# A change to a kernel

A Trainium2 kernel in raw Bass. Each change is traced through the code before it is run; then its result is given, and at the end why.

## The inputs

The reference program's inputs, by name, type and shape:

~~~text
x: float32 [16, 56, 128]
ctx_1024: float32 [16, 1500, 128]
mask_BxSxS2_if1: int32 [16, 56, 1500]
g_xattn: float32 [1]
g_ffn: float32 [1]
L0_xattn_qw: float32 [128, 128]
L0_xattn_qb: float32 [128]
L0_xattn_kw: float32 [128, 128]
L0_xattn_kb: float32 [128]
L0_xattn_vw: float32 [128, 128]
L0_xattn_vb: float32 [128]
L0_xattn_ow: float32 [128, 128]
L0_xattn_ob: float32 [128]
L0_ffn_gate_w: float32 [128, 8]
L0_ffn_bias: float32 [8]
L0_ffn_up_w: float32 [8, 128, 512]
L0_ffn_up_b: float32 [8, 512]
L0_ffn_down_w: float32 [8, 512, 128]
L0_ffn_down_b: float32 [8, 128]
L0_ffn_sw_up: float32 [128, 512]
L0_ffn_sb_up: float32 [512]
L0_ffn_sw_down: float32 [512, 128]
L0_ffn_sb_down: float32 [128]
~~~

## The kernel

This version passes the check below. Parts that the changes do not touch are left out, as marked.

~~~python
from contextlib import ExitStack
import numpy as np
import concourse.bass as bass
from concourse import mybir
ALU = mybir.AluOpType
ACT = mybir.ActivationFunctionType
F32 = mybir.dt.float32
F16 = mybir.dt.float16
I32 = mybir.dt.int32
AX = mybir.AxisListType
P = 128
B, S, D, H = 16, 56, 128, 16
DH = D // H
NK = 1500
HK = NK // 2
KT = 12
KLAST = NK - (KT - 1) * P
PAIRS = H // 2
# ... lines 19 to 22 left out
MROW = 64
ONEROW = 96
QSPLIT = ONEROW - MROW
NR = S + 1
ROWS = MROW + NR
NCH = 3
CH = 512
NB = 3
VW = DH + 1
CG = 4
CW = 32
# ... lines 34 to 36 left out
BIG = 32768.0
# ... lines 38 to 49 left out
def constants():
    row = np.arange(P)
    group, lane = row // CW, row % CW
    own = (lane[:, None] // VW == np.arange(HG)).astype(np.float32)
    first = group * CW
    den = np.stack([np.where(lane < HG * VW, first + lane // VW * VW, first), first])
    spread = (row[:, None, None] == den[None]).astype(np.float32)
    skip = np.insert(np.eye(S, dtype=np.float32), QSPLIT, 0.0, axis=0)
    mask_row = np.zeros((P, S), np.float32)
    for h in range(2):
        mask_row[MROW * h:MROW * h + NR] = skip
    halves = np.zeros((P, 2, S), np.float16)
    for h in range(2):
        halves[CW * h:CW * h + CW, h] = 1
        halves[MROW:MROW + NR, h] = skip.astype(np.float16) * np.float16(BIG)
    rank = np.tile(np.arange(E, 0, -1, dtype=np.float32), (P, TT))
    return {
        "c_f32": np.concatenate([np.eye(P, dtype=np.float32), spread.reshape(P, 2 * P), own], axis=1),
        "c_rows": mask_row,
        "c_ident_h": np.eye(QW, dtype=np.float16),
# ... lines 70 to 72 left out
def flamingo_kernel(nc, d, out):
    with ExitStack() as ctx:
        def sb(name, shape, dt=F32):
            return ctx.enter_context(nc.sbuf_tensor(name, shape, dt))
        def sem(name):
            return ctx.enter_context(nc.semaphore(name))
        c_f32 = sb("c_f32", [P, P + 2 * P + HG])
        ident = c_f32[:, 0:P]
        spread = c_f32[:, P:3 * P].rearrange("p (r m) -> p r m", r=2)
        own = c_f32[:, 3 * P:3 * P + HG]
# ... lines 83 to 93 stand in the diff
        warm = sb("warm", [P, 1])
        mask_raw = sb("mask_raw", [P, HK], I32)
        mask_abs = sb("mask_abs", [P, 1])
        any_row = sb("any_row", [P, S], F16)
        any_key = sb("any_key", [P, 2, S], F16)
        mask_add = sb("mask_add", [P, HK], F16)
# ... lines 100 to 105 stand in the diff
        qrs = sb("qrs", [P, NB, PAIRS, 2, S], F16)
        v_ext = sb("v_ext", [P, NB, KT, VPAD])
        own_pv = sb("own_pv", [P, HG, S])
        sums = sb("sums", [P, 2, S])
        max_part = sb("max_part", [QW, PAIRS, NCH])
        neg_max = sb("neg_max", [QW, PAIRS], F16)
        probs = sb("probs", [P, 4, HQ])
# ... lines 113 to 130 left out
        lnT = xnT = ctxT[:, NB - 1, 0:TOK]
        q_hi, q_lo = [probs[:, x, 0:TOK // 2].bitcast(F16) for x in range(2)]
# ... lines 133 to 139 left out
        spent = [keys[:, u, :, :].rearrange("p a k -> p (a k)") for u in range(NB)]
# ... lines 141 to 145 left out
        down_b = k_raw[0:1, 0:NE * D]
        bias_p, bias_lo = k_hi[0:2, 0:NE * D], k_lo[0:1, 0:NE * D]
        hid_raw = [probs[:, i, :] for i in range(3)]
        ring = ctx.enter_context(nc.psum_tensor("ring", [P, 3, 512], F32))
        st = ctx.enter_context(nc.psum_tensor("st", [P, 2, 2, 512], F32))
        pv = ctx.enter_context(nc.psum_tensor("pv", [P, 512], F32))
        pv_own = pv[:, 0:HG * S].rearrange("p (i q) -> p i q", i=HG)
        pv_last = pv[:, HG * S:(HG + 1) * S]
# ... lines 154 to 160 stand in the diff
        k_made k_raw_stored k_hi_made k_lo_made v_made v_stored
        scored max_read max_merged max_turned max_copied
        st_made exps_done pv_done masked pv_read sums_done spread_made recip_done attn_stored
        ffn_consts bias_loaded bias_scaled bias_hi_done bias_lo_done bias_moved
        gates_tanh projected x1_done ffn_stats ffn_step ffn_ln_done xn_turned xn_copied
        gate_made score_raw score_done route_step route_done
# ... lines 167 to 170 left out
        ctx_loaded = [sem(f"s_ctx_loaded{u}") for u in range(NB)]
        mask_placed = [sem(f"s_mask_placed{u}") for u in range(NB)]
        keys_placed = [sem(f"s_keys_placed{u}") for u in range(NB)]
        up_loaded = [sem(f"s_up_loaded{u}") for u in range(2)]
        down_loaded = [sem(f"s_down_loaded{u}") for u in range(2)]
        block = ctx.enter_context(nc.Block())
        def turn(k, u):
            return k - u + 2
        def buf(b, off):
# ... lines 180 to 185 stand in the diff
            return not isinstance(k, int) or 0 <= k + off < B
        def tile_keys(j):
            return P if j < KT - 1 else KLAST
        def chunk(c):
            return slice(c * CH, min((c + 1) * CH, NK))
        def width(c):
# ... lines 192 to 195 left out
        S_STEPS = [[m for m, place in enumerate(S_ORDER) if place[0] == j] for j in range(KT)]
        SCORES = PAIRS * NCH
        K_STEPS, ANY_STEP, V_STEPS, ATTN_STEP, TURN_STEP = (0, 1, 2), 3, (4, 5, 6), 8, 11
        NORM_STEP, RECIP_STEP = 1, 8
        def sp_load_ctx(sp, k, u):
            sp.dma_start(ctxT[:, u, :], d["ctx"][bass.ds(k, 1), :, :].rearrange("b d k -> d (b k)"))\
                .then_inc(ctx_loaded[u], 16)
# ... lines 203 to 208 stand in the diff
                sp.wait_ge(s["v_made"], NCH * (k + 1))
# ... lines 210 to 226 stand in the diff
                        .then_inc(keys_placed[w], 16)
        def pe_k(pe, b, c):
            k, u, t = b
            w = buf(b, 2)
            if c == 0:
                pe.wait_ge(ctx_loaded[w], 16 * (lap(b, 2) + 1))
                if has(k, -2):
                    pe.wait_ge(s["recip_done"], k - 1)
                elif not known(k, 0):
                    pe.wait_ge(s["v_stored"], NCH * (k + 1))
                elif not known(k, -1):
                    pe.wait_ge(s["any_done"], 1)
            elif not known(k, -1):
                pe.wait_ge(s["k_raw_stored"], NCH * (k + 1) + c)
            nc.tensor.matmul((first_k[c] if known(k, -1) else misc)[:, 0:width(c)], w_qkv[:, 1, :], ctxT[:, w, chunk(c)],
                             start=True, stop=True).then_inc(s["k_made"], 1)
        def pe_any(pe, b):
            k, u, t = b
            if not known(k, -1):
                pe.wait_ge(s["k_raw_stored"], NCH * (k + 2))
            pe.wait_ge(s["any_row_done"], k + 3)
            nc.tensor.matmul(misc[:, 0:S], ones_h[:, :], any_row[:, :], start=True, stop=True)\
                .then_inc(s["any_spread"], 1)
        def pe_attn(pe, b):
            k, u, t = b
            if has(k, 1):
                pe.wait_ge(s["v_stored"], NCH * (k + 2))
# ... lines 254 to 260 left out
        def pe_v(pe, b, c, half):
            k, u, t = b
            if c == 0 and not half:
                if has(k, 2):
# ... lines 265 to 267 left out
            elif not half:
                pe.wait_ge(s["v_stored"], NCH * (k + 1) + c)
            for i in range(2 * half, 2 * half + 2):
                j = 4 * c + i
                m = tile_keys(j)
                mm = nc.tensor.matmul(misc[0:m, i * P:(i + 1) * P], ctxT[:, buf(b, 1), j * P:j * P + m],
                                      w_qkv[:, 2, :], start=True, stop=True)
            if half:
                mm.then_inc(s["v_made"], 1)
        def pe_score(pe, b, m):
            k, u, t = b
            w = buf(b, 1)
# ... lines 280 to 286 stand in the diff
            elif not known(k, 0):
                pe.wait_ge(s["max_copied"], k + 1)
            nc.tensor.matmul(ring[0:QW, m % 2, 0:width(c)], qrs[0:ROWS, w, p, :, :].rearrange("r h q -> r (h q)"),
                             keys[0:ROWS, w, p, chunk(c)], start=True, stop=True).then_inc(s["scored"], 1)
        def pe_max_row(pe, b):
            k, u, t = b
            pe.wait_ge(s["max_merged"], k + 2)
            for p in range(PAIRS):
                mm = nc.tensor.matmul(ring[ONEROW:ONEROW + 1, p // 4, QW * (p % 4):QW * (p % 4 + 1)],
                                      neg_max[:, p:p + 1], ident_h[:, :], start=True, stop=True)
            mm.then_inc(s["max_turned"], 1)
        def pe_scores_t(pe, b, j):
# ... lines 299 to 302 left out
            if j >= 2 or not known(k, 1):
                pe.wait_ge(s["exps_done"], KT * k + j - 1)
            for p in range(PAIRS):
                mm = nc.tensor.matmul(st[0:m, j % 2, p // 4, QW * (p % 4):QW * (p % 4 + 1)],
                                      keys[0:ROWS, u, p, j * P:j * P + m],
                                      qrs[0:ROWS, u, p, :, :].rearrange("r h q -> r (h q)"),
                                      start=True, stop=True)
            mm.then_inc(s["st_made"], 1)
        def pe_pv(pe, b, j):
            k, u, t = b
            m = tile_keys(j)
            pe.wait_ge(s["exps_done"], KT * k + j + 1)
            if j == 0:
                pe.wait_ge(s["v_stored"], NCH * (k + 1))
                if not known(k, 1):
                    pe.wait_ge(s["pv_read"], 2 * k)
            first = [(g, 0) for g in range(CG)] + [(g, 1) for g in range(CG)]
            for g, last in first if j == 0 else PV_ORDER:
                rows = slice(CW * g, CW * (g + 1))
                h, n = (WIDE + g, 1) if last else (HG * g, HG)
                mm = nc.tensor.matmul(pv[rows, last * HG * S:last * HG * S + n * S],
                                      v_ext[0:m, u, j, VW * h:VW * h + CW],
                                      probs[0:m, j % 4, S * h:S * (h + n)],
                                      start=(j == 0 and not last), stop=(j == KT - 1), skip_group_check=True)
# ... lines 327 to 329 left out
        def pe_pv_pair(pe, b, j):
            k, u, t = b
            if j % 2 and j > LAG and has(k, 0):
                for i in (j - LAG - 1, j - LAG):
                    pe_pv(pe, b, i)
            if j == LAG - 1 and has(k, -1):
                for i in range(KT - LAG, KT):
                    pe_pv(pe, (k - 1, buf(b, -1), None), i)
        def pe_slot(pe, b, j, x):
            if has(b[0], 1):
# ... lines 340 to 348 left out
            if (k, j) == (B - 1, 8):
                pe.wait_ge(s["max_copied"], B)
                pe_turn_xn(pe, GROUPS[0])
            if (k, j) == (B - 1, 9):
                pe_turn_xn(pe, GROUPS[1])
        def pe_unit(pe, b):
# ... lines 355 to 361 stand in the diff
                    pe_scores_t(pe, b, j)
                pe_slot(pe, b, j, 1)
                if k >= B - 2:
                    pe_ready_tiles(pe, k, j)
                if j == ANY_STEP and has(k, 2):
                    pe_any(pe, b)
                if j == ATTN_STEP and has(k, -1):
                    pe_attn(pe, b)
                if j in V_STEPS:
                    if has(k, 1):
                        pe_v(pe, b, V_STEPS.index(j), 0)
                    pe_slot(pe, b, j, 2)
                    if has(k, 1):
                        pe_v(pe, b, V_STEPS.index(j), 1)
                pe_slot(pe, b, j, 3)
                pe_pv_pair(pe, b, j)
                pe_slot(pe, b, j, 4)
                if j == TURN_STEP and has(k, 1):
                    pe_max_row(pe, b)
# ... lines 381 to 388 stand in the diff
            k, u, t = b
            act.wait_ge(s["v_made"], NCH * (k + 1) + c + 1)
            if not known(k, 2):
                act.wait_ge(s["pv_done"], KT * (k - 1))
            src = misc[:, :].rearrange("p (i h w) -> p i h w", i=4, w=DH)
            dst = v_ext[:, buf(b, 1), 4 * c:4 * c + 4, 0:H * VW].rearrange("p i (h w) -> p i h w", w=VW)
            full = 4 if c < NCH - 1 else 3
            op = nc.scalar.activation(dst[:, 0:full, :, 1:VW], src[:, 0:full, :, :], ACT.Copy)
            if c == NCH - 1:
                op = nc.scalar.activation(dst[0:KLAST, 3, :, 1:VW], src[0:KLAST, 3, :, :], ACT.Copy)
            op.then_inc(s["v_stored"], 1)
        def act_max_row(act, b):
            k, u, t = b
            act.wait_ge(s["max_turned"], k + 2)
            nc.scalar.activation(qrs[ONEROW:ONEROW + 1, buf(b, 1), :, :, :]
                                 .rearrange("r (x p) h q -> r x (p h q)", x=2),
                                 ring[ONEROW:ONEROW + 1, 0:2, 0:4 * QW], ACT.Copy).then_inc(s["max_copied"], 1)
        def act_exp(act, b, j):
            k, u, t = b
            m = tile_keys(j)
            act.wait_ge(s["st_made"], KT * k + j + 1)
            if j >= 4 or not known(k, 1):
                act.wait_ge(s["pv_done"], KT * k + j - 3)
            nc.scalar.activation(probs[0:m, j % 4, :].rearrange("p (h c) -> p h c", h=2),
                                 st[0:m, j % 2, :, 0:HQ // 2], ACT.Exp).then_inc(s["exps_done"], 1)
        def act_unit(act, b):
            k, u, t = b
            for j in range(KT):
                if j in K_STEPS and has(k, 2):
                    act_k(act, b, K_STEPS.index(j))
                if has(k, 0):
                    act_exp(act, b, j)
                if j in V_STEPS and has(k, 1):
                    act_v(act, b, V_STEPS.index(j))
                if j == TURN_STEP and has(k, 1):
                    act_max_row(act, b)
# ... lines 425 to 433 stand in the diff
            dve.wait_ge(s["mask_abs_done"], k + 3)
            if not known(k, -1):
                dve.wait_ge(s["any_spread"], k + 2)
            nc.vector.tensor_scalar(any_row[:, :], c_rows[:, :], mask_abs[:, 0:1], 0.0,
                                    ALU.mult, ALU.is_gt).then_inc(s["any_row_done"], 1)
        def dve_any(dve, b):
            k, u, t = b
            dve.wait_ge(s["any_spread"], k + 3)
            if not known(k, -1):
                dve.wait_ge(s["qrs_made"], k + 2)
            nc.vector.scalar_tensor_tensor(out=any_key[:, :, :], in0=misc[:, 0:S].unsqueeze(1).to_broadcast([P, 2, S]),
                                           scalar=1.0, in1=halves[:, :, :], op0=ALU.min,
                                           op1=ALU.mult).then_inc(s["any_done"], 1)
        def dve_max(dve, b, m):
            k, u, t = b
            c, p = divmod(m, PAIRS)
            dve.wait_ge(s["scored"], SCORES * (k + 1) + m + 1)
            nc.vector.tensor_reduce(max_part[:, p, c:c + 1], ring[0:QW, m % 2, 0:width(c)], AX.X,
                                    ALU.max).then_inc(s["max_read"], 1)
        def dve_merge_max(dve, b):
            k, u, t = b
            dve.wait_ge(s["max_read"], SCORES * (k + 2))
            if not known(k, 0):
                dve.wait_ge(s["max_turned"], k + 1)
            nc.vector.tensor_reduce(neg_max[:, :], max_part[:, :, :], AX.X, ALU.max,
                                    negate=True).then_inc(s["max_merged"], 1)
        def dve_norm(dve, b):
            k, u, t = b
            dve.wait_ge(s["pv_done"], KT * k)
            if not known(k, 2):
                dve.wait_ge(s["attn_stored"], k - 1)
            nc.vector.tensor_tensor(own_pv[:, :, :], pv_own, own.unsqueeze(2).to_broadcast([P, HG, S]),
                                    ALU.mult).then_inc(s["pv_read"], 1)
            nc.vector.tensor_copy(sums[:, 1, :], pv_last).then_inc(s["pv_read"], 1)
            dve.wait_ge(s["pv_read"], 2 * k)
            nc.vector.tensor_reduce(sums[:, 0, :], own_pv[:, :, :].rearrange("p i q -> p q i"), AX.X,
                                    ALU.add).then_inc(s["sums_done"], 1)
# ... lines 471 to 486 left out
        def dve_unit(dve, b):
            k, u, t = b
            if known(k, 0):
                dve_mask(dve, b)
            for j in range(KT):
                if j == ANY_STEP and has(k, 1):
                    dve_max(dve, b, S_STEPS[j][0])
                if j == ANY_STEP and has(k, 2):
                    dve_any(dve, b)
                for m in S_STEPS[j][j == ANY_STEP:] if has(k, 1) else ():
                    dve_max(dve, b, m)
                if j == NORM_STEP and has(k, -1):
# ... lines 499 to 501 left out
                if j == RECIP_STEP and has(k, -1):
                    dve_recip(dve, b)
                if j == TURN_STEP - 1 and has(k, 1):
                    dve_merge_max(dve, b)
            if has(k, 3):
                dve_mask(dve, (k + 1, buf(b, 1), lap(b, 1)))
# ... lines 508 to 511 left out
        def pool_keys(pool, b, c):
            k, u, t = b
            pool.wait_ge(s["k_raw_stored"], NCH * (k + 1) + c + 1)
            if c == 0 and not known(k, -1):
                pool.wait_ge(keys_placed[buf(b, 1)], 64 * (lap(b, 1) + 1))
            nc.gpsimd.tensor_tensor(k_hi[:, chunk(c)], k_raw[:, chunk(c)], zero[:, :].to_broadcast([P, width(c)]),
                                    ALU.add).then_inc(s["k_hi_made"], 1)
            pool.wait_ge(s["k_hi_made"], NCH * (k + 2) + c + 1)
            nc.gpsimd.tensor_tensor(k_lo[:, chunk(c)], k_raw[:, chunk(c)], k_hi[:, chunk(c)],
                                    ALU.subtract).then_inc(s["k_lo_made"], 1)
        def pool_queries(pool, b):
            k, u, t = b
            pool.wait_ge(s["any_done"], k + 3)
            if not known(k, 1):
                pool.wait_ge(s["st_made"], KT * k)
            nc.gpsimd.tensor_tensor(qrs[0:ROWS, buf(b, 2), :, :, :],
                                    queries[:, :, k + 2:k + 3, :].to_broadcast([ROWS, PAIRS, 2, S]),
                                    any_key[0:ROWS, :, :].unsqueeze(1).to_broadcast([ROWS, PAIRS, 2, S]),
                                    ALU.mult).then_inc(s["qrs_made"], 1)
        def pool_attn(pool, b):
            k, u, t = b
            pool.wait_ge(s["recip_done"], k)
            nc.gpsimd.tensor_tensor(attn[:, :, bass.ds((k - 1) * S, S)], sums[:, :, :], recip[:, :, :],
                                    ALU.mult).then_inc(s["attn_stored"], 1)
        def pool_unit(pool, b):
            k, u, t = b
            if has(k, 2):
                for c in range(NCH):
# ... lines 540 to 548 left out
            if has(k, -1):
                pool_attn(pool, b)
        FIRST = (-2, -2 % NB, -2 // NB)
        def units(eng, unit, setup={}, first=-1):
            for k in range(first, B):
                if k in setup:
                    setup[k]()
                unit(eng, (k, k % NB, k // NB))
# ... lines 557 to 583 left out
        def dve_x1(dve, g, mix):
# ... lines 585 to 588 left out
            nc.vector.scalar_tensor_tensor(out=x_tok[:, t0:t1, :].rearrange("p t d -> p (t d)"),
                                           in0=mix, scalar=tanh_g[:, 0:1],
                                           in1=x_tok[:, t0:t1, :].rearrange("p t d -> p (t d)"), op0=ALU.mult,
                                           op1=ALU.add).then_inc(s["x1_done"], 1)
# ... lines 593 to 598 left out
        def dve_x1_norm(dve, t0, t1, steps):
            v, y, z = ln_var_eps[:, t0:t1], ln_rstd[:, t0:t1], ln_tmp[:, t0:t1]
            dve.wait_ge(s["ffn_stats"], 2 * t1)
            nc.vector.tensor_scalar(v, ln_mv[:, t0:t1, 1:2].rearrange("p t o -> p (t o)"), EPS, None,
                                    ALU.add).then_inc(s["ffn_step"], 1)
            dve.wait_ge(s["ffn_step"], steps + 1)
            nc.vector.tensor_scalar(z.bitcast(I32), v.bitcast(I32), 1, None,
                                    ALU.logical_shift_right).then_inc(s["ffn_step"], 1)
            dve.wait_ge(s["ffn_step"], steps + 2)
            nc.vector.tensor_scalar(y.bitcast(I32), z.bitcast(I32), -1.0, RSQRT_SEED, ALU.mult,
                                    ALU.add).then_inc(s["ffn_step"], 1)
            for i in range(3):
                dve.wait_ge(s["ffn_step"], steps + 3 * i + 3)
                nc.vector.scalar_tensor_tensor(out=z, in0=y, scalar=-0.5, in1=y, op0=ALU.mult,
                                               op1=ALU.mult).then_inc(s["ffn_step"], 1)
                dve.wait_ge(s["ffn_step"], steps + 3 * i + 4)
                nc.vector.tensor_tensor(z, z, v, ALU.mult).then_inc(s["ffn_step"], 1)
                dve.wait_ge(s["ffn_step"], steps + 3 * i + 5)
                nc.vector.scalar_tensor_tensor(out=y, in0=z, scalar=1.5, in1=y, op0=ALU.add,
                                               op1=ALU.mult).then_inc(s["ffn_step"], 1)
            dve.wait_ge(s["ffn_step"], steps + NORM_OPS)
            for t in range(t0, t1):
                nc.vector.tensor_scalar(xn[:, t, :], x_tok[:, t, :], ln_mv[:, t, 0:1], ln_rstd[:, t:t + 1],
                                        ALU.subtract, ALU.mult).then_inc(s["ffn_ln_done"], 1)
# ... lines 623 to 639 left out
        def pool_split(pool, e):
            up, down = up_w[:, e % 2, :], down_w[:, e % 2, :, :].rearrange("p c h -> p (c h)")
            if e == 0:
                pool.wait_ge(s["st_made"], KT * (B - 2))
            if e == HELD:
                pool.wait_ge(s["st_made"], KT * (B - 1))
            pool.wait_ge(up_loaded[e % 2], 16 * (e // 2 + 1))
            nc.gpsimd.tensor_scalar(up, up, W_SCALE, None, ALU.mult).then_inc(s["up_scaled"], 1)
            pool.wait_ge(down_loaded[e % 2], 16 * (e // 2 + 1))
            nc.gpsimd.tensor_scalar(down, down, W_SCALE, None, ALU.mult).then_inc(s["down_scaled"], 1)
            pool.wait_ge(s["up_scaled"], e + 1)
            nc.gpsimd.tensor_tensor(split_w[e][:, 0, 0, :], up, zero[:, :].to_broadcast([P, HID]),
                                    ALU.add).then_inc(s["up_hi_split"], 1)
            pool.wait_ge(s["down_scaled"], e + 1)
            nc.gpsimd.tensor_tensor(split_w[e][:, 1, 0, :], down, zero[:, :].to_broadcast([P, HID]),
                                    ALU.add).then_inc(s["down_hi_split"], 1)
# ... lines 656 to 661 left out
        def pool_bias(pool):
            pool.wait_ge(s["bias_loaded"], 16)
            nc.gpsimd.tensor_scalar(down_b, down_b, W_SCALE, None, ALU.mult).then_inc(s["bias_scaled"], 1)
            pool.wait_ge(s["bias_scaled"], 1)
            pool.wait_ge(keys_placed[(B - 1) % NB], 64 * ((B - 1) // NB + 1))
            nc.gpsimd.tensor_tensor(bias_p[0:1, :], down_b, zero[0:1, :].to_broadcast([1, NE * D]),
                                    ALU.add).then_inc(s["bias_hi_done"], 1)
# ... lines 669 to 702 left out
        def act_hid_hi(act, n):
# ... lines 704 to 707 left out
            nc.scalar.activation(hid[:, n % HR, 0, cols], hid_raw[n % 3][:, cols], ACT.Copy)\
# ... lines 709 to 739 left out
        def dve_combine(dve, e):
# ... lines 741 to 743 left out
            for h in range(2):
                if e == 0:
                    op = nc.vector.tensor_scalar(acc[:, TILES[h][0]:TILES[h][-1] + 1, :].rearrange("p t d -> p (t d)"),
                                                 down_banks[0][h][:, 0:P * len(TILES[h])], 1 / W_SCALE, None, ALU.mult)
                for i, t in enumerate(TILES[h] if e else ()):
                    op = nc.vector.scalar_tensor_tensor(out=acc[:, t, :], in0=down_banks[e % 2][h][:, P * i:P * (i + 1)],
                                                        scalar=route[:, e, t:t + 1], in1=acc[:, t, :],
                                                        op0=ALU.mult, op1=ALU.add)
            op.then_inc(s["combined"], 1)
        def dve_layer_norm(dve, stats, var, normed_tiles):
# ... lines 754 to 759 left out
            nc.vector.tensor_scalar(ln_rstd[:, :], ln_mv[:, :, 1:2].rearrange("p t o -> p (t o)"), EPS, None,
                                    ALU.add).then_inc(stats, 1)
# ... lines 762 to 764 left out
            for t in range(TT):
                nc.vector.tensor_scalar(xn[:, t, :], x_tok[:, t, :], ln_mv[:, t, 0:1], ln_rstd[:, t:t + 1],
                                        ALU.subtract, ALU.mult).then_inc(normed_tiles, 1)
        @block.sync
        def _(sp):
            sp.dma_start(x_tok[:, :, :], d["x"].rearrange("b q d -> (b q) d").rearrange("(t p) d -> p t d", p=P))\
                .then_inc(s["x_loaded"], 16)
# ... lines 772 to 783 stand in the diff
                                 (q_lo if r >= 2 else q_hi)[:, 2 * S:TOK]).then_inc(s["later_queries_placed"], 16)
                sp.dma_start(ow_rows[:, :, :], d["ow"]).then_inc(s["consts_loaded"], 16)
                sp.dma_start(o_bias[:, :], d["ob"].unsqueeze(0)).then_inc(s["consts_loaded"], 16)
            def load_third():
                sp_load_ctx(sp, 2, 2)
            def load_ffn():
                sp.dma_start(gate_w[:, :], d["gate_w"]).then_inc(s["ffn_consts"], 16)
                sp.dma_start(gate_b[:, :], d["gate_b"].unsqueeze(0).to_broadcast([P, E])).then_inc(s["ffn_consts"], 16)
                sp.dma_start(up_bias[:, :], d["up_b"]).then_inc(s["ffn_consts"], 16)
# ... lines 793 to 799 stand in the diff
            sp.dma_start(bias_p[1:2, :], bias_lo).then_inc(s["bias_moved"], 16)
            for e in range(2, NE):
                sp_expert(sp, e)
            x_out = out.rearrange("b q d -> (b q) d").rearrange("(t p) d -> p t d", p=P)
            for h in range(2):
                sp.wait_ge(s["out_ready"], h + 1)
                t0, t1 = TILES[h][0], TILES[h][-1] + 1
                sp.dma_start(x_out[:, t0:t1, :], x_tok[:, t0:t1, :]).then_inc(s["out_stored"], 16)
            sp.wait_ge(s["out_stored"], 32)
# ... lines 809 to 820 stand in the diff
            act.wait_ge(s["ln_stats"], 2 * TT + 1)
            nc.scalar.activation(ln_rstd[:, :], ln_rstd[:, :], ACT.Sqrt).then_inc(s["ln_var"], 1)
            act.wait_ge(s["warmed"], 1)
            nc.scalar.activation(warm[:, :], zero[:, :], ACT.Exp).then_inc(s["warmed"], 1)
            def first_k_hi(c):
                act.wait_ge(s["k_made"], c + 1)
                nc.scalar.activation(k_hi[:, chunk(c)], first_k[c][:, 0:width(c)], ACT.Identity,
                                     bias=k_bias).then_inc(s["k_hi_made"], 1)
            def copy_ln(h):
                w = P * len(TILES[h])
                act.wait_ge(s["ln_turned"], h + 1)
                nc.scalar.activation(lnT[:, 4 * P * h:4 * P * h + w], st[:, 0, h, 0:w],
                                     ACT.Copy).then_inc(s["ln_copied"], 1)
            def split_queries(h):
                cols = slice(HALF * h, HALF * h + HALF)
                act.wait_ge(s["q_scaled"], h + 1)
                nc.scalar.activation(q_hi[:, cols], q_raw[:, cols], ACT.Copy).then_inc(s["q_hi_done"], 1)
            act.wait_ge(s["qkv_loaded"], 32)
            copy_ln(0)
            for c in range(NCH):
                first_k_hi(c)
            split_queries(0)
            act.wait_ge(s["q_hi_done"], 1)
            for r in range(4):
                if r == 2:
                    copy_ln(1)
                    act.wait_ge(s["q_split"], 1)
# ... lines 848 to 853 stand in the diff
                act.wait_ge(s["ffn_consts"], 16 * NFFN)
                nc.scalar.activation(tanh_g[:, :], gates[:, :], ACT.Tanh).then_inc(s["gates_tanh"], 1)
            units(act, act_unit, {0: await_placed, B - 2: squash_gates})
            for n in range(ITEMS):
                act_gelu(act, n)
                act_hid_hi(act, n)
# ... lines 860 to 863 left out
        def _(pe):
# ... lines 865 to 873 left out
            pe.wait_ge(s["weights_loaded"], 32)
            pe.wait_ge(s["qkv_loaded"], 32)
            turn_ln(0)
            pe_k(pe, FIRST, 0)
            pe_k(pe, FIRST, 1)
            make_queries(0)
            pe_k(pe, FIRST, 2)
# ... lines 881 to 888 stand in the diff
                    mm = nc.tensor.matmul(pv[0:1, 0:D], v_bias[:, r:r + 1], ow_rows[:, r, :],
                                          start=(r == 0), stop=(r == 1))
# ... lines 891 to 897 stand in the diff
            pe_up(pe, 1)
            pe_attn(pe, (B, B % NB, B // NB))
            pe.wait_ge(s["ffn_consts"], 16 * NFFN)
            pe.wait_ge(s["xn_copied"], 2)
            pe.wait_ge(s["pv_read"], 2 * B)
            pe_gate(pe, range(0, 4))
# ... lines 904 to 906 left out
            for n in range(2, ITEMS + 2):
                if n < ITEMS:
                    pe_up(pe, n)
                pe_down(pe, n - 2)
                if n == 3:
                    pe.wait_ge(s["xn_split"], 2)
                    pe_turn_xn(pe, GROUPS[2])
                if n == HC + 1:
                    pe.wait_ge(s["xn_copied"], len(GROUPS))
# ... lines 916 to 922 stand in the diff
                .then_inc(s["v_cleared"], 1)
            dve.wait_ge(s["x_loaded"], 16)
            dve_layer_norm(dve, s["ln_stats"], s["ln_var"], s["ln_done"])
            def first_k_lo(c):
                dve.wait_ge(s["k_hi_made"], c + 1)
                nc.vector.scalar_tensor_tensor(out=k_lo[:, chunk(c)], in0=first_k[c][:, 0:width(c)], scalar=k_bias,
                                               in1=k_hi[:, chunk(c)], op0=ALU.add,
                                               op1=ALU.subtract).then_inc(s["k_lo_made"], 1)
            def scale_queries(h):
                dve.wait_ge(s["q_made"], h + 1)
                nc.vector.tensor_scalar(q_raw[:, HALF * h:HALF * h + HALF], st[:, 1, h, 0:HALF], q_bias,
                                        float(DH) ** -0.5, ALU.add, ALU.mult).then_inc(s["q_scaled"], 1)
            def split_queries(h):
                cols = slice(HALF * h, HALF * h + HALF)
                dve.wait_ge(s["q_hi_done"], h + 1)
                nc.vector.tensor_tensor(q_lo[:, cols], q_raw[:, cols], q_hi[:, cols],
# ... lines 939 to 945 stand in the diff
            first_k_lo(2)
            split_queries(0)
            dve.wait_ge(s["halves_loaded"], 16)
            dve_any(dve, FIRST)
            scale_queries(1)
            split_queries(1)
            def add_bias():
                dve.wait_ge(s["bias_folded"], 1)
                dve.wait_ge(s["consts_loaded"], 16 * NCONST)
                nc.vector.tensor_tensor(ow_rows[0:1, 0, :], pv[0:1, 0:D], o_bias[:, :],
                                        ALU.add).then_inc(s["bias_added"], 1)
            units(dve, dve_unit, {0: add_bias})
            last = (B, B % NB, B // NB)
# ... lines 959 to 961 left out
            nc.vector.tensor_tensor(attn[:, :, bass.ds((B - 1) * S, S)], sums[:, :, :], recip[:, :, :],
                                    ALU.mult).then_inc(s["attn_stored"], 1)
# ... lines 964 to 970 left out
            for n in range(2, SIGMOID_ITEM + 1):
                dve_hid_lo(dve, n)
                if n == SIGMOID_ITEM - 1:
                    dve.wait_ge(s["gate_made"], len(GROUPS))
                    nc.vector.tensor_tensor(score[:, :, :], gate_bank.rearrange("p (t e) -> p t e", e=E),
                                            gate_b[:, :].unsqueeze(1).to_broadcast([P, TT, E]),
                                            ALU.add).then_inc(s["score_raw"], 1)
# ... lines 978 to 983 left out
            def over_experts(v):
                return v.unsqueeze(2).to_broadcast([P, TT, E])
            rank3 = rank[:, :].rearrange("p (t e) -> p t e", e=E)
            for r, chosen in enumerate((pick1, pick2)):
                then(nc.vector.tensor_reduce(topv[:, r, :], score[:, :, :], AX.X, ALU.max))
                then(nc.vector.tensor_tensor(tmp[:, :, :], score[:, :, :], over_experts(topv[:, r, :]), ALU.is_equal))
                then(nc.vector.tensor_tensor(tmp[:, :, :], tmp[:, :, :], rank3, ALU.mult))
                then(nc.vector.tensor_reduce(tmpv[:, :], tmp[:, :, :], AX.X, ALU.max))
                then(nc.vector.tensor_tensor(chosen[:, :, :], tmp[:, :, :], over_experts(tmpv[:, :]), ALU.is_equal))
                dve_hid_lo(dve, SIGMOID_ITEM + 1 + r)
                if r == 0:
                    then(nc.vector.scalar_tensor_tensor(out=score[:, :, :], in0=chosen[:, :, :], scalar=-4.0,
                                                        in1=score[:, :, :], op0=ALU.mult, op1=ALU.add))
            then(nc.vector.scalar_tensor_tensor(out=tmpv[:, :], in0=topv[:, 0, :], scalar=1e-6, in1=topv[:, 1, :],
                                                op0=ALU.add, op1=ALU.add))
# ... lines 999 to 1001 left out
            for r, chosen in enumerate((pick1, pick2)):
                then(nc.vector.scalar_tensor_tensor(out=topv[:, r, :], in0=topv[:, r, :], scalar=1 / W_SCALE,
                                                    in1=tmpv[:, :], op0=ALU.mult, op1=ALU.mult))
                then(nc.vector.tensor_tensor(chosen[:, :, :], chosen[:, :, :], over_experts(topv[:, r, :]), ALU.mult))
            nc.vector.tensor_tensor(route[:, 1:NE, :].rearrange("p e t -> p t e"), pick1[:, :, :], pick2[:, :, :],
                                    ALU.add).then_inc(s["route_done"], 1)
# ... lines 1008 to 1016 left out
            nc.vector.tensor_reduce(tmpv[:, :], acc[:, :, :], AX.X, ALU.max,
                                    apply_absolute_value=True).then_inc(s["out_step"], 1)
            dve.wait_ge(s["out_step"], 1)
            nc.vector.tensor_scalar(tmpv[:, :], tmpv[:, :], 0.1, 1e-6, ALU.mult, ALU.add).then_inc(s["out_step"], 1)
# ... lines 1021 to 1023 left out
            nc.vector.tensor_scalar(tmpv[:, :], tmpv[:, :], tanh_g[:, 1:2], 0.1, ALU.mult,
                                    ALU.mult).then_inc(s["out_step"], 1)
            dve.wait_ge(s["out_step"], 4)
            for h in range(2):
                for t in TILES[h]:
                    op = nc.vector.scalar_tensor_tensor(out=x_tok[:, t, :], in0=acc[:, t, :],
                                                        scalar=tmpv[:, t:t + 1], in1=x_tok[:, t, :],
                                                        op0=ALU.mult, op1=ALU.add)
                op.then_inc(s["out_ready"], 1)
        @block.gpsimd
        def _(pool):
# ... lines 1035 to 1042 stand in the diff
                pool_split(pool, e)
_INS = {
    "x": "x", "ob": "L0_xattn_ob", "gate_w": "L0_ffn_gate_w", "gate_b": "L0_ffn_bias",
}
def kernel(**inputs):
    import concourse.bacc as _bacc
    from concourse.bass_utils import run_bass_kernel_spmd as _run
    arrays = {k: np.ascontiguousarray(inputs[v]) for k, v in _INS.items()}
# ... lines 1051 to 1057 stand in the diff
    half, lane8, pair = m // 64, m // PAIRS % DH, m % PAIRS
    perm = (2 * pair + half) * DH + lane8
    arrays["qkv"] = np.ascontiguousarray(np.stack(
        [np.asarray(inputs["L0_xattn_qw"]).T[:, perm], np.asarray(inputs["L0_xattn_kw"]).T[:, perm],
         np.asarray(inputs["L0_xattn_vw"]).T], axis=1))
    feature = np.arange(D)
    head, lane = feature // DH, feature % DH
    wide = head < WIDE
# ... lines 1066 to 1072 stand in the diff
    arrays["biases"][:, 4] = np.asarray(inputs["g_xattn"])
    arrays["biases"][:, 5] = np.asarray(inputs["g_ffn"])
    for k, routed, shared in (("up_w", "L0_ffn_up_w", "L0_ffn_sw_up"), ("up_b", "L0_ffn_up_b", "L0_ffn_sb_up"),
                              ("down_w", "L0_ffn_down_w", "L0_ffn_sw_down"),
                              ("down_b", "L0_ffn_down_b", "L0_ffn_sb_down")):
        arrays[k] = np.concatenate([np.asarray(inputs[shared])[None], np.asarray(inputs[routed])])
    arrays["up_b"] = np.ascontiguousarray(arrays["up_b"].reshape(NE * HC, P).T)
    arrays.update(constants())
    nc = _bacc.Bacc("TRN2", target_bir_lowering=False, num_devices=1)
    feeds, aps = {}, {}
    for k, a in arrays.items():
# ... lines 1084 to 1089 left out
~~~

## The check

Each version is built for the chip and then run in the instruction-level simulator with its race detector on. The run must end, and the outputs must be finite and agree with the reference within bounds. A version can fail by a data race, a semaphore race, a deadlock, NaN or inf, wrong values, a read of memory that it has not written, or a refusal by the build. The simulator fills memory that was never written with NaN and refuses most reads of bytes that still belong to an earlier tile.

## Change 1, to the kernel above

~~~diff
--- before.py
+++ after.py
@@ -83,11 +83,11 @@
         c_rows = sb("c_rows", [P, S])
         ident_h = sb("ident_h", [QW, QW], F16)
         ones_h = sb("ones_h", [P, P], F16)
-        ones_row = sb("ones_row", [1, NK], F16)
         rank = sb("rank", [P, TT * E])
         w_qkv = sb("w_qkv", [P, 3, D])
-        biases = sb("biases", [P, 6])
+        biases = sb("biases", [P, 7])
         q_bias, k_bias, v_bias, gates = biases[:, 0:1], biases[:, 1:2], biases[:, 2:4], biases[:, 4:6]
+        mask_scale = biases[:, 6:7]
         tanh_g = sb("tanh_g", [P, 2])
         queries = sb("queries", [ROWS, PAIRS, B, S], F16)
         halves = sb("halves", [P, 2, S], F16)
@@ -100,6 +100,7 @@
         ctxT = sb("ctxT", [P, NB, NK])
         k_raw = sb("k_raw", [P, NK])
         zero = sb("zero", [P, 1])
+        first_mask = k_raw[MROW:ROWS, :].bitcast(I32)
         k_hi = sb("k_hi", [P, NK], F16)
         k_lo = sb("k_lo", [P, NK], F16)
         keys = sb("keys", [P, NB, PAIRS, NK], F16)
@@ -154,7 +155,7 @@
         misc = ring[:, 2, :]
         first_k = [ring[:, 0, :], ring[:, 1, :], pv[:, :]]
         names = """
-        x_loaded mask_loaded qkv_loaded weights_loaded consts_loaded halves_loaded ones_set ones_placed
+        x_loaded mask_loaded qkv_loaded weights_loaded consts_loaded halves_loaded ones_set rows_spread abs_cleared
         ln_stats ln_var ln_done ln_turned ln_copied q_made q_scaled q_hi_done q_split zero_set query_ones_set
         queries_placed later_queries_placed v_padded v_cleared warmed bias_folded bias_added
         mask_abs_done any_row_done any_spread any_done mask_ready qrs_made
@@ -180,6 +181,8 @@
             return (b[1] + off) % NB
         def lap(b, off):
             return b[2] + (b[1] + off) // NB
+        def masks_placed(b, off):
+            return 32 * (lap(b, off) + (buf(b, off) > 0))
         def known(k, below):
             return isinstance(k, int) and k < below
         def has(k, off):
@@ -203,6 +206,19 @@
         def sp_load_mask(sp, k):
             sp.dma_start(mask_raw[:, :], d["mask"][bass.ds(k, 1), :, :].rearrange("b q k -> q (b k)"))\
                 .then_inc(s["mask_loaded"], 16)
+        def sp_place_mask(sp, b):
+            k, u, t = b
+            w = buf(b, 2)
+            sp.wait_ge(s["mask_ready"], k + 3)
+            sp.wait_ge(s["mask_abs_done"], k + 3)
+            if has(k, 3):
+                sp_load_mask(sp, k + 3)
+            if not known(k, 1):
+                sp.wait_ge(s["st_made"], KT * k)
+            for h in range(2):
+                sp.dma_start(keys[MROW:ROWS, w, :, h * HK:(h + 1) * HK],
+                             mask_add[MROW * h:MROW * h + NR, :].unsqueeze(1)
+                             .to_broadcast([NR, PAIRS, HK])).then_inc(mask_placed[w], 16)
         def sp_unit(sp, b):
             k, u, t = b
             if has(k, 3) and not known(k, 0):
@@ -210,17 +226,8 @@
                 sp_load_ctx(sp, k + 3, u)
             if has(k, 2):
                 w = buf(b, 2)
-                sp.wait_ge(s["mask_ready"], k + 3)
-                sp.wait_ge(s["mask_abs_done"], k + 3)
-                if has(k, 3) and not known(k, -1):
-                    sp_load_mask(sp, k + 3)
-                if not known(k, 1):
-                    sp.wait_ge(s["st_made"], KT * k)
-                for h in range(2):
-                    for r0, r1 in ((0, QSPLIT), (QSPLIT + 1, NR)):
-                        sp.dma_start(keys[MROW + r0:MROW + r1, w, :, h * HK:(h + 1) * HK],
-                                     mask_add[MROW * h + r0:MROW * h + r1, :].unsqueeze(1)
-                                     .to_broadcast([r1 - r0, PAIRS, HK])).then_inc(mask_placed[w], 16)
+                if not known(k, -1):
+                    sp_place_mask(sp, b)
                 sp.wait_ge(s["k_lo_made"], NCH * (k + 3))
                 for r in range(4):
                     sp.dma_start(keys[r:MROW:4, w, :, :], (k_lo if r % 2 else k_hi)[:, :])\
@@ -280,7 +287,10 @@
             c, p = divmod(m, PAIRS)
             if m == 0:
                 pe.wait_ge(s["qrs_made"], k + 2)
-                pe.wait_ge(mask_placed[w], 64 * (lap(b, 1) + 1))
+                if known(k, 0):
+                    pe.wait_ge(s["rows_spread"], 2)
+                else:
+                    pe.wait_ge(mask_placed[w], masks_placed(b, 1))
                 pe.wait_ge(keys_placed[w], 64 * (lap(b, 1) + 1))
             if m >= 2:
                 pe.wait_ge(s["max_read"], SCORES * (k + 1) + m - 1)
@@ -355,7 +365,7 @@
             k, u, t = b
             for j in range(KT):
                 if j in K_STEPS:
-                    if has(k, 2):
+                    if has(k, 2) and not known(k, 0):
                         pe_k(pe, b, K_STEPS.index(j))
                     pe_slot(pe, b, j, 0)
                 if has(k, 0):
@@ -381,8 +391,9 @@
         def act_k(act, b, c):
             k, u, t = b
             act.wait_ge(s["k_made"], NCH * (k + 2) + c + 1)
-            if not known(k, -1):
-                act.wait_ge(s["k_lo_made"], NCH * (k + 1) + c + 1)
+            act.wait_ge(s["k_lo_made"], NCH * (k + 1) + c + 1)
+            if known(k, 0):
+                act.wait_ge(s["mask_abs_done"], 1)
             nc.scalar.activation(k_raw[:, chunk(c)], misc[:, 0:width(c)], ACT.Identity,
                                  bias=k_bias).then_inc(s["k_raw_stored"], 1)
         def act_v(act, b, c):
@@ -425,9 +436,9 @@
         def dve_mask(dve, b):
             k, u, t = b
             dve.wait_ge(s["mask_loaded"], 16 * (k + 3))
-            if not known(k, -1):
-                dve.wait_ge(mask_placed[buf(b, 1)], 64 * (lap(b, 1) + 1))
-            nc.vector.tensor_scalar(mask_add[:, :], mask_raw[:, :], 0.0, -BIG,
+            if not known(k, 0):
+                dve.wait_ge(mask_placed[buf(b, 1)], masks_placed(b, 1))
+            nc.vector.tensor_scalar(mask_add[:, :], mask_raw[:, :], 0.0, mask_scale,
                                     ALU.is_equal, ALU.mult).then_inc(s["mask_ready"], 1)
             nc.vector.tensor_reduce(mask_abs[:, :], mask_raw[:, :], AX.X, ALU.max, apply_absolute_value=True)\
                 .then_inc(s["mask_abs_done"], 1)
@@ -772,12 +783,11 @@
             sp_load_ctx(sp, 0, 0)
             sp.dma_start(halves[:, :, :], d["c_halves"]).then_inc(s["halves_loaded"], 16)
             sp.dma_start(c_rows[:, :], d["c_rows"]).then_inc(s["consts_loaded"], 16)
-            sp.wait_ge(s["ones_set"], 2)
-            sp.dma_start(keys[ONEROW:ONEROW + 1, :, :, :].rearrange("r u p k -> r (u p) k"),
-                         ones_row[:, :].unsqueeze(1).to_broadcast([1, NB * PAIRS, NK])).then_inc(s["ones_placed"], 16)
             def load_second():
+                sp.wait_ge(s["mask_loaded"], 16)
                 sp_load_ctx(sp, 1, 1)
                 sp_load_mask(sp, 1)
+            def place_queries():
                 sp.wait_ge(s["q_split"], 2)
                 for r in range(4):
                     sp.dma_start(queries[r:MROW:4, :, 2:B, :].rearrange("i p b q -> i p (b q)"),
@@ -793,7 +803,7 @@
                 sp.dma_start(rank[:, :], d["c_rank"]).then_inc(s["ffn_consts"], 16)
                 for e in range(2):
                     sp_expert(sp, e)
-            units(sp, sp_unit, {-1: load_second, 0: load_third, 2: load_ffn}, first=-2)
+            units(sp, sp_unit, {-2: load_second, -1: place_queries, 0: load_third, 2: load_ffn}, first=-2)
             sp.wait_ge(s["k_lo_made"], NCH * B)
             sp.dma_start(down_b, d["down_b"].rearrange("e h -> (e h)").unsqueeze(0)).then_inc(s["bias_loaded"], 16)
             sp.wait_ge(s["bias_lo_done"], 1)
@@ -809,12 +819,13 @@
         NFFN = 4
         SIGMOID_ITEM = HC + 3
         NCONST = 3
+        SPREAD = 6
         @block.scalar
         def _(act):
             nc.scalar.dma_start(w_qkv[:, :, :], d["qkv"]).then_inc(s["qkv_loaded"], 16)
             nc.scalar.dma_start(biases[:, :], d["biases"]).then_inc(s["qkv_loaded"], 16)
             nc.scalar.dma_start(c_f32[:, :], d["c_f32"]).then_inc(s["weights_loaded"], 16)
-            nc.scalar.dma_start(mask_raw[:, :], d["mask"][0, :, :]).then_inc(s["mask_loaded"], 16)
+            nc.scalar.dma_start(first_mask, d["first_mask"]).then_inc(s["mask_loaded"], 16)
             nc.scalar.dma_start(ident_h[:, :], d["c_ident_h"]).then_inc(s["weights_loaded"], 16)
             act.wait_ge(s["zero_set"], 1)
             nc.scalar.activation(warm[:, :], zero[:, :], ACT.Sqrt).then_inc(s["warmed"], 1)
@@ -848,6 +859,10 @@
                 nc.scalar.dma_start(queries[r:MROW:4, :, 0:2, :].rearrange("i p b q -> i p (b q)"),
                                     (q_lo if r >= 2 else q_hi)[:, 0:2 * S]).then_inc(s["queries_placed"], 16)
             split_queries(1)
+            act.wait_ge(s["mask_ready"], 1)
+            nc.scalar.activation(keys[MROW:ROWS, 0, SPREAD:PAIRS, :],
+                                 keys[MROW:ROWS, 0, 0:1, :].to_broadcast([NR, PAIRS - SPREAD, NK]),
+                                 ACT.Copy).then_inc(s["rows_spread"], 1)
             def await_placed():
                 act.wait_ge(s["later_queries_placed"], 64)
             def squash_gates():
@@ -881,8 +896,9 @@
             turn_ln(1)
             make_queries(1)
             pe_any(pe, FIRST)
-            def await_ones():
-                pe.wait_ge(s["ones_placed"], 16)
+            def second_k():
+                for c in range(NCH):
+                    pe_k(pe, (-1, -1 % NB, -1 // NB), c)
             def fold_bias():
                 pe.wait_ge(s["consts_loaded"], 16 * NCONST)
                 for r in range(2):
@@ -891,7 +907,7 @@
                 mm.then_inc(s["bias_folded"], 1)
                 pe.wait_ge(s["q_scaled"], 2)
                 pe.wait_ge(s["bias_added"], 1)
-            units(pe, pe_unit, {-1: await_ones, 0: fold_bias})
+            units(pe, pe_unit, {-1: second_k, 0: fold_bias})
             for j in range(KT - LAG, KT):
                 pe_pv(pe, (B - 1, (B - 1) % NB, None), j)
             pe_up(pe, 0)
@@ -916,7 +932,7 @@
                     pe_gate(pe, GROUPS[2])
         @block.vector
         def _(dve):
-            nc.vector.memset(ones_row[:, :], 1.0).then_inc(s["ones_set"], 1)
+            nc.vector.memset(mask_abs[:, :], 0.0).then_inc(s["abs_cleared"], 1)
             nc.vector.memset(ones_h[:, :], 1.0).then_inc(s["ones_set"], 1)
             nc.vector.memset(v_ext[:, :, :, H * VW:VPAD], 0.0).then_inc(s["v_padded"], 1)
             nc.vector.memset(v_ext[:, :, :, 0:H * VW].rearrange("p u j (h w) -> p (u j) h w", w=VW)[:, :, :, 0:1], 1.0)\
@@ -939,7 +955,15 @@
                                         ALU.subtract).then_inc(s["q_split"], 1)
             dve.wait_ge(s["qkv_loaded"], 32)
             dve.wait_ge(s["consts_loaded"], 16)
-            dve_mask(dve, FIRST)
+            dve.wait_ge(s["mask_loaded"], 16)
+            nc.vector.tensor_scalar(keys[MROW:ROWS, 0, 0, :], first_mask, 0.0, mask_scale[MROW:ROWS, :],
+                                    ALU.is_equal, ALU.mult).then_inc(s["mask_ready"], 1)
+            dve.wait_ge(s["abs_cleared"], 1)
+            nc.vector.tensor_reduce(mask_abs[MROW:ROWS, :], first_mask, AX.X, ALU.max, apply_absolute_value=True)\
+                .then_inc(s["mask_abs_done"], 1)
+            dve.wait_ge(s["mask_abs_done"], 1)
+            nc.vector.tensor_scalar(any_row[:, :], c_rows[:, :], mask_abs[:, 0:1], 0.0,
+                                    ALU.mult, ALU.is_gt).then_inc(s["any_row_done"], 1)
             for c in range(2):
                 first_k_lo(c)
             scale_queries(0)
@@ -1035,8 +1059,14 @@
             nc.gpsimd.memset(zero[:, :], 0.0).then_inc(s["zero_set"], 1)
             pool.wait_ge(s["zero_set"], 1)
             nc.gpsimd.memset(queries[MROW:ROWS, :, :, :], 1.0).then_inc(s["query_ones_set"], 1)
+            pool.wait_ge(s["query_ones_set"], 1)
+            pool.wait_ge(s["mask_ready"], 1)
+            nc.gpsimd.tensor_tensor(keys[MROW:ROWS, 0, 1:SPREAD, :],
+                                    keys[MROW:ROWS, 0, 0:1, :].to_broadcast([NR, SPREAD - 1, NK]),
+                                    zero[MROW:ROWS, :].unsqueeze(2).to_broadcast([NR, SPREAD - 1, NK]),
+                                    ALU.add).then_inc(s["rows_spread"], 1)
+            pool.wait_ge(s["rows_spread"], 1)
             pool.wait_ge(s["queries_placed"], 64)
-            pool.wait_ge(s["query_ones_set"], 1)
             pool_queries(pool, FIRST)
             units(pool, pool_unit)
             for e in range(2, NE):
@@ -1051,7 +1081,9 @@
     arrays["ctx"] = np.ascontiguousarray(np.asarray(inputs["ctx_1024"]).transpose(0, 2, 1))
     mask = np.asarray(inputs["mask_BxSxS2_if1"]).reshape(B, S, 2, HK)
     arrays["mask"] = np.ones((B, P, HK), np.int32)
+    arrays["first_mask"] = np.insert(np.asarray(inputs["mask_BxSxS2_if1"])[0], QSPLIT, 0, axis=0)
     for h in range(2):
+        arrays["mask"][:, MROW * h + QSPLIT] = 0
         arrays["mask"][:, MROW * h:MROW * h + QSPLIT] = mask[:, 0:QSPLIT, h]
         arrays["mask"][:, MROW * h + QSPLIT + 1:MROW * h + NR] = mask[:, QSPLIT:S, h]
     m = np.arange(D)
@@ -1066,7 +1098,8 @@
     place = (np.where(wide, CW * (head // HG) + VW * (head % HG), CW * (head - WIDE)) + 1 + lane, np.where(wide, 0, 1))
     arrays["ow"] = np.zeros((P, 2, D), np.float32)
     arrays["ow"][place] = np.asarray(inputs["L0_xattn_ow"]).T
-    arrays["biases"] = np.zeros((P, 6), np.float32)
+    arrays["biases"] = np.zeros((P, 7), np.float32)
+    arrays["biases"][:, 6] = np.where(m % MROW == QSPLIT, 1.0, -BIG)
     arrays["biases"][:, 0] = np.asarray(inputs["L0_xattn_qb"])[perm]
     arrays["biases"][:, 1] = np.asarray(inputs["L0_xattn_kb"])[perm]
     arrays["biases"][place[0], 2 + place[1]] = np.asarray(inputs["L0_xattn_vb"])
~~~

### Trace

1. The diff in order.
- Allocation: drops `ones_row`; `biases` becomes `[P, 7]` with `mask_scale`; `first_mask` aliases `k_raw[64:121]` as int32.
- Names: `ones_placed` goes; `rows_spread` and `abs_cleared` come.
- `masks_placed(b, off)` is the new target for `mask_placed`.
- `sp_place_mask` replaces four DMAs by two of 57 rows and is skipped at k=-2.
- `pe_score` waits `rows_spread` 2 at k=-1, else `masks_placed`.
- `pe_unit` skips `pe_k` at k=-1; `second_k` runs it beforehand.
- `act_k` always waits `k_lo_made`, plus `mask_abs_done` at k=-1.
- `dve_mask` uses `mask_scale` and skips its wait at k=-1.
- SP: the ones DMA goes; `load_second` moves to -2, `place_queries` is at -1.
- ACT: loads `first_mask`; copies pair 0 of `keys` slot 0 to pairs 6–7, inc `rows_spread`.
- DVE: clears `mask_abs`, writes pair 0 of slot 0, reduces, makes `any_row`.
- Pool: copies pair 0 to pairs 1–5, inc `rows_spread`, then waits it.
- Host: `first_mask`, zeroed QSPLIT rows, `biases` column 6.

2. Values. `QSPLIT` = 32. Host rows 32 and 96 of `mask` are 0, and column 6 is 1.0 there (`m % MROW == QSPLIT`, `m = np.arange(D)` already set), -32768 elsewhere. So `is_equal` then `mult` gives 1.0 in the ones row and -32768 or zero elsewhere, all fp16-representable. For batch 0, `np.insert` at 32 puts the zero row at partition 64+32 = 96, matching `ONEROW`. The query factor there stays 0, since `halves` carries a zero at the split row. Every slot gets its ones row with its mask, so the removed DMA is covered.

3. `mask_placed` counts. Slot 1 is first placed at k=-1: b=(-1,2,-1), w=(2+2)%3=1, two DMAs give 32. The reader at k=0 has `lap`=0, `buf`=1, target 32. Slot 2 is placed at k=0; the reader at k=1 expects 32. Slot 0 is first placed by DMA at k=1 for batch 3; the reader at k=2 has `lap`=1, `buf`=0, target 32. The next lap of slot 1, read at k=3 from b=(3,0,1), asks 64, its second placement. At the end, batch 15 is slot 0, lap 5, target 160: five placements (3,6,9,12,15). The counts agree.

4. `mask_loaded`. ACT's load gives 16; SP waits 16 before `sp_load_mask(sp, 1)`. Can DVE's wait for 16 be met by SP's DMA? No: SP's increments begin only after the first 16. `dve_mask` at k=-1 waits 32, and batch 2 loads after `mask_ready` 2 and `mask_abs_done` 2. Each value has one possible meaning.

5. `k_raw` alias. Does `act_k` at k=-1 overwrite the mask still being read? It waits `mask_abs_done` 1, the reduce's completion, and ACT has already waited `mask_ready` 1 for the other reader. Closed. `k_lo_made` at k=-1 was waited for before too, since `known(-1, -1)` is false.

6. Hang search. `second_k` c=0 waits `ctx_loaded[1]` 16, loaded at SP's -2 setup, and `any_done` 1 from `dve_any(FIRST)`. c=1 waits `k_raw_stored` 1, from ACT's unit -1 j=0, whose own waits are `k_made` 4, `k_lo_made` 1 and `mask_abs_done` 1. c=2 follows likewise. ACT reaches its unit after `split_queries(1)` (needs `q_scaled` 2 from DVE) and `mask_ready` 1, issued on DVE long before. DVE needs neither Pool nor the spread. Pool needs `mask_ready` only, then `queries_placed`, started from ACT before its spread. No cycle appears. `ones_set` now reaches 1, and the one printed waiter for 2 is removed; `pe_any` is covered by `any_row_done`, a later DVE instruction. Whether an unprinted line waits for it is not judged.

7. Operands of the new copies. DVE: output, input and pointer scalar all start at partition 64. Pool: `keys[64:121,0,0:1,:]` broadcast to [57,5,1500] and `zero` as [57,1,1] broadcast likewise; all are SBUF, and the Trainium skill bars GpSimd only from PSUM. Source pair 0 and outputs 1–5 are disjoint. ACT writes pairs 6–7, disjoint from Pool's. Pair 0 is written by DVE and both copiers wait `mask_ready` 1. PE's wait for 2 on `rows_spread` needs both copies and hence pair 0.

8. `mask_abs`: the memset covers all 128 rows, `abs_cleared` is waited, the reduce writes 64–120, and `mask_abs_done` is waited before `any_row`. Rows 0–63 contribute 0; the sum over partitions still marks each query, because the whole 1500-key row is in one partition. Closed.

9. `rows_spread` has two producers: ACT's copy (`.then_inc(s["rows_spread"], 1)`) and Pool's add (the same). PE's wait for 2 is the total, so it has one meaning. Pool's next line is `pool.wait_ge(s["rows_spread"], 1)`. Which increment satisfies it? Is ACT's ordered after Pool's? ACT's copy waits `q_scaled` 2 (through `split_queries(1)`) and `mask_ready` 1; these come from DVE and PE, none of which waits on Pool's copy. Is Pool's ordered after ACT's? Pool waits `zero_set`, `query_ones_set` and `mask_ready` before its add, none from ACT's copy. So the increments are unordered, and the wait for 1 can be met by Pool's own completion or by ACT's while Pool's add still runs. The skill describes the engines as independent processors synchronised only through semaphores, so no other order exists.

10. Could the ambiguity be excused because the wait protects nothing? Pool's following `pool_queries` touches `queries` and `qrs`, not `keys`. The check nevertheless treats a wait that different increments can meet as a failure in itself. Elsewhere the printed code keeps such producers in order: `mask_loaded` (step 4) has SP's extra wait, and `consts_loaded`'s later DMAs come after `q_split` 2, which DVE issues after its wait for 16.

11. Weighing. The counts, the alias, the values and the progress of all engines close. What remains is the shared `rows_spread` with a partial wait of 1 on Pool, present on every schedule as a structural ambiguity. The forecast is that the semaphore check flags it, with a pass possible only if the detector ignores a wait that guards no data.

Verdict before the run: it fails with a semaphore race (chance of passing: 14 in 100).

### Result

The version failed with a semaphore race.

~~~text
SemaphoreRace: Pool (I-9090) waits for semaphore $107 s_rows_spread >= 1, which can be met by Pool (I-9087) (incremented it to 1) and also by Activation (I-340) (incremented it to 2): on hardware the wait may pass after either.
~~~

## Trying a fix

Step 9 found this fault. The message's waiter I-9090 is Pool's `pool.wait_ge(s["rows_spread"], 1)`; I-9087 is Pool's own add and I-340 is Activation's copy, two unordered producers of `s_rows_spread`. Giving the add its own count preserves the intended wait.

~~~diff
--- before.py
+++ after.py
@@ -157,4 +157,5 @@
         names = """
         x_loaded mask_loaded qkv_loaded weights_loaded consts_loaded halves_loaded ones_set rows_spread abs_cleared
+        pool_rows_spread
         ln_stats ln_var ln_done ln_turned ln_copied q_made q_scaled q_hi_done q_split zero_set query_ones_set
         queries_placed later_queries_placed v_padded v_cleared warmed bias_folded bias_added
@@ -289,5 +290,6 @@
                 pe.wait_ge(s["qrs_made"], k + 2)
                 if known(k, 0):
-                    pe.wait_ge(s["rows_spread"], 2)
+                    pe.wait_ge(s["rows_spread"], 1)
+                    pe.wait_ge(s["pool_rows_spread"], 1)
                 else:
                     pe.wait_ge(mask_placed[w], masks_placed(b, 1))
@@ -1065,6 +1067,6 @@
                                     keys[MROW:ROWS, 0, 0:1, :].to_broadcast([NR, SPREAD - 1, NK]),
                                     zero[MROW:ROWS, :].unsqueeze(2).to_broadcast([NR, SPREAD - 1, NK]),
-                                    ALU.add).then_inc(s["rows_spread"], 1)
-            pool.wait_ge(s["rows_spread"], 1)
+                                    ALU.add).then_inc(s["pool_rows_spread"], 1)
+            pool.wait_ge(s["pool_rows_spread"], 1)
             pool.wait_ge(s["queries_placed"], 64)
             pool_queries(pool, FIRST)
~~~

Each semaphore now has one producer and reaches exactly 1, so Pool's wait means its own add, and the two PE waits together cover pairs 1 to 7. Neither copy waits on PE's first score, so no cycle is added. One more semaphore is used, a small risk. A second fault hidden by the first, perhaps in a left-out line, is the main risk; the printed mask counts close. Chance of passing: 85 in 100.

The patched version passed the check.

The pass confirms that Pool's wait, now met only by its own add, was the fault the check refused, and that the added semaphore fits. The patched version was not run on a chip. The patch cures the fault: PE still needs both copies, the two copies may still overlap, and only one more semaphore is spent.

## Why change 1 failed

The deciding rule is the message's: alternative, unordered increments must not be able to satisfy one wait. An increment left uncounted is safe if it is ordered after the wait or after the increments that the wait counted; here ACT's and Pool's are neither. Before the change the mask rows came by DMA under `mask_placed`, so no such wait existed.

On a chip the early pass would matter if something after the wait needed Pool's add. In the printed lines the next Pool work is `pool_queries`, which reads `queries` and `any_key` and writes `qrs`, while the add writes `keys`. PE's wait for 2 was already exact. So in the printed code the two share no bytes; the failing version was not run on a chip.

The trace in hindsight. The forecast before the run was right, and step 9 decided it. Step 10 correctly noted that the wait guards no bytes of `keys` and that this does not excuse it. Step 2's "stays 0" holds only for what `pool_queries` writes and `pe_score` reads: `act_max_row` later writes the turned `neg_max` into `qrs` at `ONEROW`, before `pe_scores_t` reads it. Step 6 left the unprinted `ones_set` waiters unjudged. Its statement that DVE does not need Pool is too broad: `dve_layer_norm` is given `ln_var`, which ACT raises only after its wait for Pool's `zero_set`. That memset stands ahead of all the Pool waits that the change adds, so no cycle follows from it. The patched version keeps the alias, the mask counts, `second_k` and the broadcast copies, so its pass settles in the simulator whether they run and give values within bounds; it does not settle that for a chip.

To carry over. When two engines increment one semaphore, check every wait below the total, including one on a producing engine itself: if an increment that the wait does not count can meet it in place of one that it counts, and is ordered neither after the wait nor after the increments that it counts, the checker refuses that wait even where it protects no data.
